# A change to a kernel

A Trainium2 kernel in raw Bass. Each change is traced through the code before it is run; then its result is given, and at the end why.

## The inputs

From the reference program:

~~~python
kernel_name = 'mk_adj_resnorm_d1_adj_r2_9a4d7a'
_drawn_inputs = setup_inputs
def setup_inputs(seed: int=0):
    np.random.seed(seed)
    _w = jnp.asarray
    def _rec_inputs():
        import jax
        import jax.numpy as jnp
        _gk = jax.random.key(seed)
        x = -0.0005207 + 1.001 * jax.random.normal(jax.random.fold_in(_gk, 1), (8, 1024, 64), jnp.float32)
        _a = jax.random.bernoulli(jax.random.fold_in(_gk, 2), 0.0078125, (1024, 1024))
        _a = jnp.logical_or(_a, jnp.swapaxes(_a, -1, -2))
        _a = jnp.logical_or(_a, jnp.eye(1024, dtype=bool))
        _af = _a.astype(jnp.float32)
        _af = _af * jax.random.uniform(jax.random.fold_in(_gk, 3), (1024, 1024), jnp.float32, 0.05, 1)
        adj = _af
        return (x, adj)
    x, adj = _rec_inputs()
    def _L0_gnn_setup():
        import jax, jax.numpy as jnp
        import numpy as np
        B, N, C_IN, C_OUT = (16, 1024, 64, 64)
        key = jax.random.key(seed)
        ks = jax.random.split(key, 7)
        scale = 1.0 / np.sqrt(C_IN)
        return {'x': jax.random.normal(ks[0], (B, N, C_IN), dtype=jnp.float32), 'adj': jax.random.uniform(ks[1], (N, N), dtype=jnp.float32), 'Wq': jax.random.normal(ks[2], (C_OUT, C_IN), dtype=jnp.float32) * scale, 'bq': jax.random.normal(ks[3], (C_OUT,), dtype=jnp.float32) * scale, 'Wk': jax.random.normal(ks[4], (C_OUT, C_IN), dtype=jnp.float32) * scale, 'bk': jax.random.normal(ks[5], (C_OUT,), dtype=jnp.float32) * scale, 'Wv': jax.random.normal(ks[6], (C_OUT, C_IN), dtype=jnp.float32) * scale}
    _L0_gnn_all = _L0_gnn_setup()
    _L0_gnn_in = {k: v for k, v in _L0_gnn_all.items() if k in ('Wq', 'bq', 'Wk', 'bk', 'Wv')}
    del _L0_gnn_all
    return {'x': x, 'adj': adj, 'L0_gnn_Wq': _L0_gnn_in['Wq'], 'L0_gnn_bq': _L0_gnn_in['bq'], 'L0_gnn_Wk': _L0_gnn_in['Wk'], 'L0_gnn_bk': _L0_gnn_in['bk'], 'L0_gnn_Wv': _L0_gnn_in['Wv']}
def setup_inputs(seed=0):
    import zlib
    import numpy as np
    out = dict(_drawn_inputs(seed))
    spreads = {}
    factors = {}
    for name, (base, spread) in spreads.items():
        noise = np.random.default_rng([zlib.crc32(name.encode()), seed]).standard_normal(out[name].shape)
        drawn = base * np.exp(spread * noise) if base else spread * noise
        out[name] = jnp.asarray(drawn.astype(out[name].dtype))
    for name, factor in factors.items():
        out[name] = (out[name] * factor).astype(out[name].dtype)
    return out
~~~

## The kernel

This version passes the check below. Lines that stand in the diff are not repeated here, as marked.

~~~python
from contextlib import ExitStack
import concourse.bass as bass
from concourse import mybir
F32 = mybir.dt.float32
F32R = mybir.dt.float32r
ALU = mybir.AluOpType
ACT = mybir.ActivationFunctionType
AX_X = mybir.AxisListType.X
B, N, C = 8, 1024, 64
P = 128
NCH = N // P
BANK = 512
HALVES = N // BANK
STEPS = NCH // 2
# ... lines 15 to 26 stand in the diff
            return ctx.enter_context(nc.sbuf_tensor(name, shape, dt))
        def pb(name, shape):
# ... lines 29 to 44 stand in the diff
        adj_raw = sb("adj_raw", [P, RAW_ADJ, NCH * P])
        adj_high = sb("adj_high", [P, ADJ_BUFS, NCH * P], F32R)
        adj_low = sb("adj_low", [P, ADJ_BUFS, NCH * P], F32R)
        ax = sb("ax", [P, NCH, B * C])
        ax_scaled = sb("ax_scaled", [P, 2, NCH, C])
        probs = sb("probs", [P, 2, NCH, N])
        neg_max = sb("neg_max", [P, 2, NCH])
        sums = sb("sums", [P, 2, NCH])
        recip = sb("recip", [P, 2, NCH])
        agg = sb("agg", [P, N])
        y = sb("y", [P, NCH, C])
        cent = sb("cent", [P, NCH, C])
        square = sb("square", [P, NCH, C])
        normed = sb("normed", [P, NCH, C])
        y_sum = sb("y_sum", [P, NCH])
        neg_mean = sb("neg_mean", [P, NCH])
        sq_sum = sb("sq_sum", [P, NCH])
        var_eps = sb("var_eps", [P, NCH])
        rstd = sb("rstd", [P, NCH])
        neg_half = sb("neg_half", [P, NCH])
        start_mark = sb("start_mark", [P, 16])
        scores = [pb(f"scores{i}", [P, N]) for i in range(SCORE_BUFS)]
        acc = pb("acc", [P, N])
        misc = pb("misc", [P, N])
        w_landed = sem("w_landed")
        x_landed = sem("x_landed")
        xn_landed = [sem(f"xn_landed{i}") for i in range(4)]
        adj_landed = [sem(f"adj_landed{i}") for i in range(RAW_ADJ)]
        out_stored = sem("out_stored")
        q_projected = sem("q_projected")
        k_projected = sem("k_projected")
        scores_ready = sem("scores_ready")
        ax_ready = sem("ax_ready")
        aggregated = sem("aggregated")
        mixed = sem("mixed")
        w_rounded = sem("w_rounded")
        x_rounded = sem("x_rounded")
        xn_rounded = sem("xn_rounded")
        adj_rounded = sem("adj_rounded")
        q_rounded = sem("q_rounded")
        k_rounded = sem("k_rounded")
        exp_done = sem("exp_done")
        agg_copied = sem("agg_copied")
        w_split = sem("w_split")
        q_split = sem("q_split")
        k_split_done = sem("k_split_done")
        max_done = sem("max_done")
        ax_copied = sem("ax_copied")
        recip_done = sem("recip_done")
        residual_added = sem("residual_added")
        summed = sem("summed")
        mean_done = sem("mean_done")
# ... lines 97 to 102 stand in the diff
        xn_split_g = sem("xn_split_g")
        adj_split = sem("adj_split")
        ax_divided = sem("ax_divided")
        centered = sem("centered")
        squared = sem("squared")
        normalized = sem("normalized")
        XN_PARTS = len(xn_landed)
        XN_K = NCH // XN_PARTS
        FROM_ONE = (k_split_done, residual_added, agg_copied, scores_ready, mixed, centered,
                    aggregated, normalized, out_stored)
        def after(count):
            return count + 1
        def exp_count(batch, chunks):
            return batch * NCH + (chunks + SCORE_BUFS)
        def ax_count(group):
            return group + (1 + Y_BANKS)
        block = ctx.enter_context(nc.Block())
        @block.sync
        def _(sp):
            def load_x(batch):
                for half in range(2):
                    sp.dma_start(x_raw[half * C:(half + 1) * C, :], xT[batch]).then_inc(x_landed, 16)
            def load_adj(j):
                if j >= RAW_ADJ:
                    sp.wait_ge(adj_split, j - RAW_ADJ + 1)
                sp.dma_start(adj_raw[:, j % RAW_ADJ, :], adjT[j]).then_inc(adj_landed[j % RAW_ADJ], 16)
            load_x(0)
# ... lines 130 to 173 stand in the diff
                for s in range(2):
                    j = 2 * u + s
# ... lines 176 to 185 stand in the diff
                pe.wait_ge(adj_split, group + 1)
                pe.wait_ge(ax_copied, group + 1)
# ... lines 188 to 193 stand in the diff
                    last = nc.tensor.matmul(rows, b[:, ms], xn_high[:, k, :], start=False,
                                            stop=(k == NCH - 1))
                last.then_inc(ax_ready, 1)
            def aggregate(b, par, u):
                if u == 0:
                    pe.wait_ge(ax_divided, b + 1)
                    pe.wait_ge(exp_done, exp_count(b, NCH))
                    pe.wait_ge(agg_copied, after(b))
                for h in range(HALVES):
                    for s in range(2):
                        last = nc.tensor.matmul(
                            acc[s * C:(s + 1) * C, h * BANK:(h + 1) * BANK],
                            ax_scaled[:, par, 2 * u + s, :],
                            probs[:, par, 2 * u + s, h * BANK:(h + 1) * BANK],
                            start=(u == 0), stop=(u == STEPS - 1))
                last.then_inc(aggregated, 1)
            def mix(b):
# ... lines 211 to 281 stand in the diff
                for s in range(2):
                    j = 2 * u + s
                    act.wait_ge(max_done, batch * NCH + (j + 1))
# ... lines 285 to 344 stand in the diff
                    dve.wait_ge(scores_ready, after(batch * NCH + (j + 1)))
                    nc.vector.tensor_reduce(neg_max[:, par, j:j + 1], scores[s][:, :], AX_X, ALU.max,
                                            negate=True).then_inc(max_done, 1)
            def reciprocals(batch, par):
                dve.wait_ge(exp_done, exp_count(batch, NCH))
                nc.vector.reciprocal(recip[:, par, :], sums[:, par, :]).then_inc(recip_done, 1)
            def residual_and_mean(b):
                dve.wait_ge(mixed, after(b + 1))
                dve.wait_ge(centered, after(b))
                nc.vector.tensor_tensor(y[:, :, :], misc[:, :].rearrange("p (k c) -> p k c", k=NCH)[:, :, 0:C],
                                        x_nodes[:, :, bass.ds(b * C, C)], ALU.add).then_inc(residual_added, 1)
                dve.wait_ge(residual_added, after(b + 1))
                nc.vector.tensor_reduce(y_sum[:, :], y[:, :, :], AX_X, ALU.add).then_inc(summed, 1)
                dve.wait_ge(summed, b + 1)
                nc.vector.tensor_scalar(neg_mean[:, :], y_sum[:, :], -1.0 / C, None, ALU.mult).then_inc(mean_done, 1)
            def inverse_deviation(b):
                dve.wait_ge(squared, b + 1)
# ... lines 362 to 400 stand in the diff
                pool.wait_ge(x_rounded, batch + 1)
                nc.gpsimd.tensor_tensor(x_split[C:P, :], x_raw[C:P, :], bits(x_split[C:P, :]),
                                        ALU.subtract).then_inc(x_split_done, 1)
                pool.wait_ge(x_split_done, batch + 1)
            def divide_ax(b, par):
                pool.wait_ge(recip_done, b + 1)
                nc.gpsimd.tensor_tensor(ax_scaled[:, par, :, :], ax[:, :, bass.ds(b * C, C)],
                                        recip[:, par, :].unsqueeze(2).broadcast_to([P, NCH, C]),
                                        ALU.mult).then_inc(ax_divided, 1)
            def center_and_square(b):
                pool.wait_ge(mean_done, b + 1)
                pool.wait_ge(normalized, after(b))
                nc.gpsimd.tensor_tensor(cent[:, :, :], y[:, :, :],
                                        neg_mean[:, :].unsqueeze(2).broadcast_to([P, NCH, C]),
                                        ALU.add).then_inc(centered, 1)
                pool.wait_ge(centered, after(b + 1))
                nc.gpsimd.tensor_tensor(square[:, :, :], cent[:, :, :], cent[:, :, :], ALU.mult).then_inc(squared, 1)
            def normalize(b):
                pool.wait_ge(var_done, b + 1)
                nc.gpsimd.tensor_tensor(rstd[:, :], var_eps[:, :], neg_half[:, :], ALU.pow).then_inc(rstd_done, 1)
                pool.wait_ge(rstd_done, b + 1)
                pool.wait_ge(out_stored, after(b * 16))
                nc.gpsimd.tensor_tensor(normed[:, :, :], cent[:, :, :],
                                        rstd[:, :].unsqueeze(2).broadcast_to([P, NCH, C]),
# ... lines 425 to 477 stand in the diff
            for name, a in arrays.items()]
    out = nc.dram_tensor("out", (B, P, NCH * C), F32, kind="ExternalOutput").ap()
    gnn_resnorm_kernel(nc, *args, out)
    r = run_bass_kernel_spmd(nc, [arrays], core_ids=[0])
    got = r.results[0]["out"]
    return laid(got.reshape(B, P, NCH, C).transpose(0, 2, 1, 3).reshape(B, N, C))
~~~

## The check

Each version is built for the chip and then run in the instruction-level simulator with its race detector on. The run must end, and the outputs must be finite and agree with the reference within bounds. A version can fail by a data race, a semaphore race, a deadlock, NaN or inf, wrong values, a read of memory that it has not written, or a refusal by the build. The simulator fills memory that was never written with NaN and refuses most reads of bytes that still belong to an earlier tile.

## Change 1, to the kernel above

~~~diff
--- before.py
+++ after.py
@@ -15,12 +15,13 @@
 EPS = 1e-5
 SCORE_BUFS = 2
 Y_BANKS = 2
-RAW_ADJ = 4
+RAW_ADJ = 2
 ADJ_BUFS = 2
 HEAD = 2
+LOOPED = B - HEAD - 2
 def bits(ap):
     return ap.bitcast(F32)
-def gnn_resnorm_kernel(nc: bass.Bass, xT, xn, adjT, wqT, bq, wkT, bk, wvT, out):
+def gnn_resnorm_kernel(nc: bass.Bass, xT, xn, adjT, w_all, out):
     ctx = ExitStack()
     with ctx:
         def sb(name, shape, dt=F32):
@@ -29,16 +30,17 @@
             return ctx.enter_context(nc.psum_tensor(name, shape, F32))
         def sem(name):
             return ctx.enter_context(nc.semaphore(name))
-        w_raw = sb("w_raw", [P, 2, P])
+        weights = sb("weights", [P, 3 * P + 2])
+        w_raw = weights[:, 0:2 * P].rearrange("p (w c) -> p w c", w=2)
+        wv = weights[:, 2 * P:3 * P]
+        bias = weights[:, 3 * P:3 * P + 2]
         w_high = sb("w_high", [P, 2, P], F32R)
         w_low = sb("w_low", [P, 2, P], F32R)
-        wv = sb("wv", [P, P])
-        bias = sb("bias", [P, 2])
         x_raw = sb("x_raw", [P, N])
         x_split = sb("x_split", [P, N], F32R)
-        q_high = sb("q_high", [P, N], F32R)
-        q_low = sb("q_low", [P, N], F32R)
-        k_split = sb("k_split", [P, N], F32R)
+        q_high = sb("q_high", [P, 2, N], F32R)
+        q_low = sb("q_low", [P, 2, N], F32R)
+        k_split = sb("k_split", [P, 2, N], F32R)
         x_nodes = sb("x_nodes", [P, NCH, B * C])
         xn_high = sb("xn_high", [P, NCH, B * C], F32R)
         xn_low = sb("xn_low", [P, NCH, B * C], F32R)
@@ -97,6 +99,7 @@
         var_summed = sem("var_summed")
         var_done = sem("var_done")
         rstd_done = sem("rstd_done")
+        xn_rounded_v = sem("xn_rounded_v")
         xn_split_v = sem("xn_split_v")
         constant_set = sem("constant_set")
         x_split_done = sem("x_split_done")
@@ -130,44 +133,41 @@
             for part in range(XN_PARTS):
                 ks = slice(part * XN_K, (part + 1) * XN_K)
                 sp.dma_start(x_nodes[:, ks, :], xn[:, ks, :]).then_inc(xn_landed[part], 16)
-            for j in range(RAW_ADJ):
+            for j in range(NCH):
                 load_adj(j)
-            for b in range(1, HEAD + 1):
-                sp.wait_ge(x_split_done, b)
-                load_x(b)
-            for j in range(RAW_ADJ, NCH):
-                load_adj(j)
+                x_ahead = {1: 1, 3: 2, 5: 3}.get(j)
+                if x_ahead:
+                    sp.wait_ge(x_split_done, x_ahead)
+                    load_x(x_ahead)
             def store(b):
                 sp.wait_ge(normalized, after(b + 1))
                 sp.dma_start(out[b], normed[:, :, :]).then_inc(out_stored, 16)
-            with sp.Fori(0, (B - HEAD) // 2) as i:
+            with sp.Fori(0, LOOPED // 2) as i:
                 for par in range(2):
                     b = i * 2 + par
-                    sp.wait_ge(x_split_done, b + HEAD + 1)
-                    load_x((b + HEAD + 1) % B)
+                    sp.wait_ge(x_split_done, b + HEAD + 2)
+                    load_x(b + HEAD + 2)
                     store(b)
-            for b in range(B - HEAD, B):
+            for b in range(LOOPED, B):
                 store(b)
             sp.wait_ge(out_stored, after(16 * B))
-            sp.wait_ge(x_landed, 32 * (B + 1))
         @block.tensor
         def _(pe):
-            def project(batch):
+            def project(batch, w):
                 pe.wait_ge(x_split_done, batch + 1)
-                for w, done in ((0, q_projected), (1, k_projected)):
-                    for h in range(HALVES):
-                        if w == 0:
-                            pe.wait_ge(k_split_done, after(batch * HALVES))
-                        else:
-                            pe.wait_ge(q_split, batch * HALVES + (h + 1))
-                        cols = slice(h * BANK, (h + 1) * BANK)
-                        nc.tensor.matmul(misc[:, cols], w_high[:, w, :], x_split[:, cols],
-                                         start=True, stop=False)
-                        nc.tensor.matmul(misc[:, cols], w_low[:, w, :], x_split[:, cols],
-                                         start=False, stop=True).then_inc(done, 1)
+                for h in range(HALVES):
                     if w == 0:
-                        yield
-            def score(batch, u):
+                        pe.wait_ge(k_split_done, after(batch * HALVES))
+                        done = q_projected
+                    else:
+                        pe.wait_ge(q_split, batch * HALVES + (h + 1))
+                        done = k_projected
+                    cols = slice(h * BANK, (h + 1) * BANK)
+                    nc.tensor.matmul(misc[:, cols], w_high[:, w, :], x_split[:, cols],
+                                     start=True, stop=False)
+                    nc.tensor.matmul(misc[:, cols], w_low[:, w, :], x_split[:, cols],
+                                     start=False, stop=True).then_inc(done, 1)
+            def score(batch, par, u):
                 if u == 0:
                     pe.wait_ge(q_split, batch * HALVES + HALVES)
                     pe.wait_ge(k_split_done, after(batch * HALVES + HALVES))
@@ -176,10 +176,10 @@
                     pe.wait_ge(exp_done, exp_count(batch, j + 1 - SCORE_BUFS))
                     for h in range(HALVES):
                         cols = slice(h * BANK, (h + 1) * BANK)
-                        keys = k_split[:, j * P:(j + 1) * P]
-                        nc.tensor.matmul(scores[s][:, cols], keys, q_high[:, cols],
+                        keys = k_split[:, par, j * P:(j + 1) * P]
+                        nc.tensor.matmul(scores[s][:, cols], keys, q_high[:, par, cols],
                                          start=True, stop=False)
-                        last = nc.tensor.matmul(scores[s][:, cols], keys, q_low[:, cols],
+                        last = nc.tensor.matmul(scores[s][:, cols], keys, q_low[:, par, cols],
                                                 start=False, stop=True)
                     last.then_inc(scores_ready, 1)
             def adj_times_x(group, u):
@@ -188,6 +188,12 @@
                 rows = acc[:, (u % Y_BANKS) * BANK:(u % Y_BANKS + 1) * BANK]
                 a, b = adj_high[:, u % ADJ_BUFS, :], adj_low[:, u % ADJ_BUFS, :]
                 for k in range(NCH):
+                    if group == 0 and k % XN_K == 0:
+                        part = k // XN_K
+                        if part < XN_PARTS // 2:
+                            pe.wait_ge(xn_split_v, part + 1)
+                        else:
+                            pe.wait_ge(xn_split_g, part + 1 - XN_PARTS // 2)
                     ms = slice(k * P, (k + 1) * P)
                     nc.tensor.matmul(rows, a[:, ms], xn_high[:, k, :], start=(k == 0), stop=False)
                     nc.tensor.matmul(rows, a[:, ms], xn_low[:, k, :], start=False, stop=False)
@@ -211,71 +217,71 @@
                 pe.wait_ge(agg_copied, after(b + 1))
                 for k in range(NCH):
                     last = nc.tensor.matmul(misc[:, k * P:(k + 1) * P], agg[:, k * P:(k + 1) * P],
-                                            wv[:, :], start=True, stop=True)
+                                            wv, start=True, stop=True)
                 last.then_inc(mixed, 1)
             pe.wait_ge(w_split, 1)
-            with pe.Fori(0, HEAD) as b:
-                for _ in project(b):
-                    pass
-                score(b, 0)
-                pe.wait_ge(xn_split_v, 2)
-                pe.wait_ge(xn_split_g, 2)
+            project(0, 0)
+            project(0, 1)
+            score(0, 0, 0)
+            score(0, 0, 1)
+            for b in range(HEAD):
                 for u in range(STEPS):
                     adj_times_x(b * STEPS + u, u)
-                    if u + 1 < STEPS:
-                        score(b, u + 1)
+                    if u == 0:
+                        project(b + 1, 0)
+                    if u == 1:
+                        project(b + 1, 1)
+                    ahead = b * STEPS + u + 2
+                    if ahead < HEAD * STEPS:
+                        score(ahead // STEPS, ahead // STEPS, ahead % STEPS)
             pe.wait_ge(ax_copied, ax_count(NCH - 1))
-            with pe.Fori(0, (B - HEAD) // 2) as i:
+            def batch(b, par, scoring, projecting):
+                pe.wait_ge(residual_added, after(b))
+                for u in range(STEPS):
+                    aggregate(b, par, u)
+                    if projecting and u == 0:
+                        project(b + HEAD + 1, 0)
+                    if projecting and u == 1:
+                        project(b + HEAD + 1, 1)
+                    if scoring and u < STEPS - 1:
+                        score(b + HEAD, par, u)
+                if projecting:
+                    pe.wait_ge(k_split_done, after((b + HEAD + 2) * HALVES))
+                mix(b)
+                if scoring:
+                    score(b + HEAD, par, STEPS - 1)
+            with pe.Fori(0, LOOPED // 2) as i:
                 for par in range(2):
-                    b = i * 2 + par
-                    pe.wait_ge(residual_added, after(b))
-                    projection = project(b + HEAD)
-                    next(projection)
-                    aggregate(b, par, 0)
-                    for _ in projection:
-                        pass
-                    aggregate(b, par, 1)
-                    score(b + HEAD, 0)
-                    aggregate(b, par, 2)
-                    score(b + HEAD, 1)
-                    aggregate(b, par, 3)
-                    score(b + HEAD, 2)
-                    pe.wait_ge(k_split_done, after((b + HEAD + 1) * HALVES))
-                    mix(b)
-                    score(b + HEAD, 3)
-            for b in range(B - HEAD, B):
-                for u in range(STEPS):
-                    aggregate(b, b % 2, u)
-                pe.wait_ge(residual_added, after(b))
-                mix(b)
+                    batch(i * 2 + par, par, True, True)
+            for b in range(LOOPED, B):
+                batch(b, b % 2, b + HEAD < B, b + HEAD + 1 < B)
         @block.scalar
         def _(act):
-            for w, (mat, vec) in enumerate(((wqT, bq), (wkT, bk))):
-                for r in range(2):
-                    for c in range(2):
-                        act.dma_start(w_raw[r * C:(r + 1) * C, w, c * C:(c + 1) * C], mat).then_inc(w_landed, 16)
-                    act.dma_start(bias[r * C:(r + 1) * C, w:w + 1], vec).then_inc(w_landed, 16)
-            for r in range(2):
-                for c in range(2):
-                    act.dma_start(wv[r * C:(r + 1) * C, c * C:(c + 1) * C], wvT).then_inc(w_landed, 16)
-            def round_x(batch, first=False):
+            act.dma_start(weights[:, :], w_all).then_inc(w_landed, 16)
+            def round_x(batch):
                 act.wait_ge(x_landed, batch * 32 + 32)
-                if not first:
+                if not isinstance(batch, int) or batch > 0:
                     act.wait_ge(k_projected, batch * HALVES)
                 nc.scalar.activation(x_split[:, :], x_raw[:, :], ACT.Copy).then_inc(x_rounded, 1)
-            def round_q(batch):
+            def round_q(batch, par):
                 for h in range(HALVES):
                     cols = slice(h * BANK, (h + 1) * BANK)
                     act.wait_ge(q_projected, batch * HALVES + (h + 1))
-                    act.wait_ge(scores_ready, after(batch * NCH))
-                    nc.scalar.activation(q_high[:, cols], misc[:, cols], ACT.Identity,
+                    if not isinstance(batch, int) or batch > 1:
+                        act.wait_ge(scores_ready, after((batch - 1) * NCH))
+                    nc.scalar.activation(q_high[:, par, cols], misc[:, cols], ACT.Identity,
                                          bias=bias[:, 0:1]).then_inc(q_rounded, 1)
-            def round_k(batch):
+            def round_k(batch, par):
                 for h in range(HALVES):
                     cols = slice(h * BANK, (h + 1) * BANK)
                     act.wait_ge(k_projected, batch * HALVES + (h + 1))
-                    nc.scalar.activation(k_split[:, cols], misc[:, cols], ACT.Identity,
+                    nc.scalar.activation(k_split[:, par, cols], misc[:, cols], ACT.Identity,
                                          bias=bias[:, 1:2]).then_inc(k_rounded, 1)
+            def round_adj(group):
+                act.wait_ge(adj_landed[group % RAW_ADJ], 16 * (group // RAW_ADJ + 1))
+                act.wait_ge(ax_copied, group + 1)
+                nc.scalar.activation(adj_high[:, group % ADJ_BUFS, :], adj_raw[:, group % RAW_ADJ, :],
+                                     ACT.Copy).then_inc(adj_rounded, 1)
             def exps(batch, par, u, aggregating=None):
                 if aggregating is not None:
                     act.wait_ge(aggregated, after(aggregating * STEPS + (u + 1)))
@@ -285,60 +291,73 @@
                     nc.scalar.activation(probs[:, par, j, :], scores[s][:, :], ACT.Exp,
                                          bias=neg_max[:, par, j:j + 1],
                                          accum_out=sums[:, par, j:j + 1]).then_inc(exp_done, 1)
-            act.wait_ge(w_landed, 16 * 16)
-            nc.scalar.activation(w_high[:, :, :], w_raw[:, :, :], ACT.Copy).then_inc(w_rounded, 1)
-            round_x(0, first=True)
-            for part in range(XN_PARTS):
+            act.wait_ge(w_landed, 16)
+            nc.scalar.activation(w_high[:, :, :], w_raw, ACT.Copy).then_inc(w_rounded, 1)
+            round_x(0)
+            round_q(0, 0)
+            round_k(0, 0)
+            for part in range(XN_PARTS // 2, XN_PARTS):
                 act.wait_ge(xn_landed[part], 16)
                 ks = slice(part * XN_K, (part + 1) * XN_K)
                 nc.scalar.activation(xn_high[:, ks, :], x_nodes[:, ks, :], ACT.Copy).then_inc(xn_rounded, 1)
-            with act.Fori(0, HEAD) as b:
-                round_q(b)
-                round_k(b)
+            round_adj(0)
+            exps(0, 0, 0)
+            round_x(1)
+            round_adj(1)
+            exps(0, 0, 1)
+            for b in range(HEAD):
                 for u in range(STEPS):
-                    act.wait_ge(adj_landed[u], b * 16 + 16)
-                    act.wait_ge(ax_copied, b * STEPS + (u + 1))
-                    nc.scalar.activation(adj_high[:, u % ADJ_BUFS, :], adj_raw[:, u, :],
-                                         ACT.Copy).then_inc(adj_rounded, 1)
-                    exps(b, b, u)
+                    if b * STEPS + u + 2 < NCH:
+                        round_adj(b * STEPS + u + 2)
+                    if u == 0:
+                        round_q(b + 1, (b + 1) % 2)
                     if u == 1:
-                        round_x(b + 1)
-            with act.Fori(0, (B - HEAD) // 2) as i:
+                        round_k(b + 1, (b + 1) % 2)
+                    if u == 2:
+                        round_x(b + 2)
+                    ahead = b * STEPS + u + 2
+                    if ahead < HEAD * STEPS:
+                        exps(ahead // STEPS, ahead // STEPS, ahead % STEPS)
+            def batch(b, par, scoring, projecting, splitting):
+                for u in range(STEPS):
+                    if projecting and u == 0:
+                        round_q(b + HEAD + 1, 1 - par)
+                    if projecting and u == 1:
+                        round_k(b + HEAD + 1, 1 - par)
+                    if splitting and u == 2:
+                        round_x(b + HEAD + 2)
+                    if u == STEPS - 1:
+                        act.wait_ge(aggregated, after(b * STEPS + STEPS))
+                        act.wait_ge(mixed, after(b))
+                        nc.scalar.activation(agg[:, :], acc[:, :], ACT.Copy).then_inc(agg_copied, 1)
+                    if scoring and u < STEPS - 1:
+                        exps(b + HEAD, par, u, b)
+                if scoring:
+                    exps(b + HEAD, par, STEPS - 1, b)
+            with act.Fori(0, LOOPED // 2) as i:
                 for par in range(2):
-                    b = i * 2 + par
-                    round_q(b + HEAD)
-                    round_k(b + HEAD)
-                    exps(b + HEAD, par, 0, b)
-                    round_x(b + HEAD + 1)
-                    exps(b + HEAD, par, 1, b)
-                    act.wait_ge(aggregated, after(b * STEPS + STEPS))
-                    act.wait_ge(mixed, after(b))
-                    nc.scalar.activation(agg[:, :], acc[:, :], ACT.Copy).then_inc(agg_copied, 1)
-                    exps(b + HEAD, par, 2, b)
-                    exps(b + HEAD, par, 3, b)
-            for b in range(B - HEAD, B):
-                act.wait_ge(aggregated, after(b * STEPS + STEPS))
-                act.wait_ge(mixed, after(b))
-                nc.scalar.activation(agg[:, :], acc[:, :], ACT.Copy).then_inc(agg_copied, 1)
+                    batch(i * 2 + par, par, True, True, True)
+            for b in range(LOOPED, B):
+                batch(b, b % 2, b + HEAD < B, b + HEAD + 1 < B, b + HEAD + 2 < B)
         @block.vector
         def _(dve):
             starts = [exp_done] * SCORE_BUFS + [ax_copied] * Y_BANKS + list(FROM_ONE)
             for n, semaphore in enumerate(starts):
                 nc.vector.memset(start_mark[:, n:n + 1], 0.0).then_inc(semaphore, 1)
-            def split_q(batch):
+            def split_q(batch, par):
                 for h in range(HALVES):
                     cols = slice(h * BANK, (h + 1) * BANK)
                     dve.wait_ge(q_rounded, batch * HALVES + (h + 1))
                     nc.vector.scalar_tensor_tensor(
-                        out=q_low[:, cols], in0=misc[:, cols], scalar=bias[:, 0:1],
-                        in1=bits(q_high[:, cols]), op0=ALU.add, op1=ALU.subtract).then_inc(q_split, 1)
-            def split_k(batch):
+                        out=q_low[:, par, cols], in0=misc[:, cols], scalar=bias[:, 0:1],
+                        in1=bits(q_high[:, par, cols]), op0=ALU.add, op1=ALU.subtract).then_inc(q_split, 1)
+            def split_k(batch, par):
                 for h in range(HALVES):
                     cols = slice(h * BANK, (h + 1) * BANK)
                     dve.wait_ge(k_rounded, batch * HALVES + (h + 1))
                     nc.vector.scalar_tensor_tensor(
-                        out=k_split[C:P, cols], in0=misc[C:P, cols], scalar=bias[C:P, 1:2],
-                        in1=bits(k_split[C:P, cols]), op0=ALU.add, op1=ALU.subtract).then_inc(k_split_done, 1)
+                        out=k_split[C:P, par, cols], in0=misc[C:P, cols], scalar=bias[C:P, 1:2],
+                        in1=bits(k_split[C:P, par, cols]), op0=ALU.add, op1=ALU.subtract).then_inc(k_split_done, 1)
             def maxima(batch, par, u):
                 for s in range(2):
                     j = 2 * u + s
@@ -362,39 +381,61 @@
                 nc.vector.tensor_reduce(sq_sum[:, :], square[:, :, :], AX_X, ALU.add).then_inc(var_summed, 1)
                 dve.wait_ge(var_summed, b + 1)
                 nc.vector.tensor_scalar(var_eps[:, :], sq_sum[:, :], 1.0 / C, EPS, ALU.mult, ALU.add).then_inc(var_done, 1)
+            def split_x(batch):
+                dve.wait_ge(x_rounded, batch + 1)
+                nc.vector.tensor_tensor(x_split[C:P, :], x_raw[C:P, :], bits(x_split[C:P, :]),
+                                        ALU.subtract).then_inc(x_split_done, 1)
             dve.wait_ge(w_rounded, 1)
-            nc.vector.tensor_tensor(w_low[:, :, :], w_raw[:, :, :], bits(w_high[:, :, :]), ALU.subtract).then_inc(w_split, 1)
+            nc.vector.tensor_tensor(w_low[:, :, :], w_raw, bits(w_high[:, :, :]), ALU.subtract).then_inc(w_split, 1)
+            split_x(0)
             for part in range(XN_PARTS // 2):
-                dve.wait_ge(xn_rounded, part + 1)
                 ks = slice(part * XN_K, (part + 1) * XN_K)
+                dve.wait_ge(xn_landed[part], 16)
+                nc.vector.tensor_copy(xn_high[:, ks, :], x_nodes[:, ks, :]).then_inc(xn_rounded_v, 1)
+                dve.wait_ge(xn_rounded_v, part + 1)
                 nc.vector.tensor_tensor(xn_low[:, ks, :], x_nodes[:, ks, :], bits(xn_high[:, ks, :]),
                                         ALU.subtract).then_inc(xn_split_v, 1)
-            with dve.Fori(0, HEAD) as b:
-                split_q(b)
-                split_k(b)
+                if part == 0:
+                    split_q(0, 0)
+                    split_k(0, 0)
+            maxima(0, 0, 0)
+            split_x(1)
+            maxima(0, 0, 1)
+            for b in range(HEAD):
                 for u in range(STEPS):
-                    maxima(b, b, u)
-                    dve.wait_ge(ax_ready, b * STEPS + (u + 1))
-                    nc.vector.tensor_copy(ax[:, b * STEPS + u, :],
+                    group = b * STEPS + u
+                    dve.wait_ge(ax_ready, group + 1)
+                    nc.vector.tensor_copy(ax[:, group, :],
                                           acc[:, (u % Y_BANKS) * BANK:(u % Y_BANKS + 1) * BANK]).then_inc(ax_copied, 1)
-            reciprocals(0, 0)
-            with dve.Fori(0, (B - HEAD) // 2) as i:
+                    if u == 0:
+                        split_q(b + 1, (b + 1) % 2)
+                    if u == 1:
+                        split_k(b + 1, (b + 1) % 2)
+                    if u == 2:
+                        split_x(b + 2)
+                    ahead = group + 2
+                    if ahead < HEAD * STEPS:
+                        maxima(ahead // STEPS, ahead // STEPS, ahead % STEPS)
+                    if ahead == HEAD * STEPS - 1:
+                        reciprocals(0, 0)
+            def batch(b, par, scoring, projecting, following):
+                if following:
+                    reciprocals(b + 1, 1 - par)
+                for u in range(STEPS):
+                    if projecting and u == 0:
+                        split_q(b + HEAD + 1, 1 - par)
+                    if projecting and u == 1:
+                        split_k(b + HEAD + 1, 1 - par)
+                    if u == STEPS - 1:
+                        residual_and_mean(b)
+                    if scoring:
+                        maxima(b + HEAD, par, u)
+                inverse_deviation(b)
+            with dve.Fori(0, LOOPED // 2) as i:
                 for par in range(2):
-                    b = i * 2 + par
-                    split_q(b + HEAD)
-                    split_k(b + HEAD)
-                    reciprocals(b + 1, 1 - par)
-                    maxima(b + HEAD, par, 0)
-                    maxima(b + HEAD, par, 1)
-                    maxima(b + HEAD, par, 2)
-                    residual_and_mean(b)
-                    maxima(b + HEAD, par, 3)
-                    inverse_deviation(b)
-            for b in range(B - HEAD, B):
-                if b + 1 < B:
-                    reciprocals(b + 1, (b + 1) % 2)
-                residual_and_mean(b)
-                inverse_deviation(b)
+                    batch(i * 2 + par, par, True, True, True)
+            for b in range(LOOPED, B):
+                batch(b, b % 2, b + HEAD < B, b + HEAD + 1 < B, b + 1 < B)
         @block.gpsimd
         def _(pool):
             def split_x(batch):
@@ -425,53 +466,46 @@
                                         ALU.mult).then_inc(normalized, 1)
             nc.gpsimd.memset(neg_half[:, :], -0.5).then_inc(constant_set, 1)
             pool.wait_ge(constant_set, 1)
-            split_x(0)
             for part in range(XN_PARTS // 2, XN_PARTS):
-                pool.wait_ge(xn_rounded, part + 1)
+                pool.wait_ge(xn_rounded, part + 1 - XN_PARTS // 2)
                 ks = slice(part * XN_K, (part + 1) * XN_K)
                 nc.gpsimd.tensor_tensor(xn_low[:, ks, :], x_nodes[:, ks, :], bits(xn_high[:, ks, :]),
                                         ALU.subtract).then_inc(xn_split_g, 1)
-            with pool.Fori(0, HEAD) as b:
-                for u in range(STEPS):
-                    pool.wait_ge(adj_rounded, b * STEPS + (u + 1))
-                    nc.gpsimd.tensor_tensor(adj_low[:, u % ADJ_BUFS, :], adj_raw[:, u, :],
-                                            bits(adj_high[:, u % ADJ_BUFS, :]), ALU.subtract).then_inc(adj_split, 1)
-                    if u == 1:
-                        pool.wait_ge(adj_split, b * STEPS + (u + 1))
-                        split_x(b + 1)
+            for j in range(NCH):
+                pool.wait_ge(adj_rounded, j + 1)
+                nc.gpsimd.tensor_tensor(adj_low[:, j % ADJ_BUFS, :], adj_raw[:, j % RAW_ADJ, :],
+                                        bits(adj_high[:, j % ADJ_BUFS, :]), ALU.subtract).then_inc(adj_split, 1)
             pool.wait_ge(ax_copied, ax_count(NCH - 1))
             divide_ax(0, 0)
-            with pool.Fori(0, (B - HEAD) // 2) as i:
-                for par in range(2):
-                    b = i * 2 + par
+            def batch(b, par, splitting, following):
+                if following:
                     pool.wait_ge(aggregated, after(b * STEPS))
                     divide_ax(b + 1, 1 - par)
+                if splitting:
                     pool.wait_ge(ax_divided, b + 2)
-                    split_x(b + HEAD + 1)
-                    center_and_square(b)
-                    normalize(b)
-            for b in range(B - HEAD, B):
-                if b + 1 < B:
-                    pool.wait_ge(aggregated, after(b * STEPS))
-                    divide_ax(b + 1, (b + 1) % 2)
+                    split_x(b + HEAD + 2)
                 center_and_square(b)
                 normalize(b)
+            with pool.Fori(0, LOOPED // 2) as i:
+                for par in range(2):
+                    batch(i * 2 + par, par, True, True)
+            for b in range(LOOPED, B):
+                batch(b, b % 2, b + HEAD + 2 < B, b + 1 < B)
 def kernel(x, adj, L0_gnn_Wq, L0_gnn_bq, L0_gnn_Wk, L0_gnn_bk, L0_gnn_Wv):
     import numpy as np
     import concourse.bacc as bacc
     from concourse.bass_utils import run_bass_kernel_spmd
     def laid(a):
         return np.ascontiguousarray(a)
+    def twice(a):
+        return np.tile(a, (2, 2))
     x, adj = np.asarray(x), np.asarray(adj)
     arrays = {
         "xT": laid(x.transpose(0, 2, 1)),
         "xn": laid(x.reshape(B, NCH, P, C).transpose(2, 1, 0, 3).reshape(P, NCH, B * C)),
         "adjT": laid(adj.reshape(NCH, P, NCH, P).transpose(0, 3, 2, 1).reshape(NCH, P, NCH * P)),
-        "wqT": laid(np.asarray(L0_gnn_Wq).T),
-        "bq": laid(np.asarray(L0_gnn_bq).reshape(C, 1)),
-        "wkT": laid(np.asarray(L0_gnn_Wk).T),
-        "bk": laid(np.asarray(L0_gnn_bk).reshape(C, 1)),
-        "wvT": laid(np.asarray(L0_gnn_Wv).T),
+        "w_all": laid(np.hstack([twice(np.asarray(w).T) for w in (L0_gnn_Wq, L0_gnn_Wk, L0_gnn_Wv)]
+                                + [np.tile(np.asarray(v).reshape(C, 1), (2, 1)) for v in (L0_gnn_bq, L0_gnn_bk)])),
     }
     nc = bacc.Bacc("TRN2", target_bir_lowering=False, num_devices=1)
     args = [nc.dram_tensor(name, a.shape, mybir.dt.from_np(a.dtype), kind="ExternalInput").ap()
~~~

### Trace

1. The hunks in order:
 - Constants: `RAW_ADJ` 4 to 2, `LOOPED` = 4. One `w_all` input replaces five.
 - SBUF: one `weights` [128, 386] with views `w_raw`, `wv`, `bias`; `q_high`, `q_low`, `k_split` gain two slots.
 - Semaphores: `xn_rounded_v` is new; `adj_landed` shrinks to two.
 - sync: x loads sit between adj loads; the loop loads `b + 4`; the final `x_landed` wait goes.
 - tensor: head unrolled, scores two steps ahead, projection one batch earlier (`b + 3` during batch `b`), xn waits inside group 0.
 - scalar: `round_q`/`round_k` take a slot; xn parts 2 and 3 only; `round_adj` hoisted.
 - vector: rounds xn parts 0 and 1 itself, does `split_x` for batches 0 to 3, gets `batch`.
 - gpsimd: `split_x` for batches 4 to 7 only.
 - host: `w_all` built with `twice`.

2. Space, per partition. weights 1544, w_high and w_low 2048, x_raw and x_split 8192, q/k 24576, x_nodes and its two splits 49152, adj 24576, ax 16384, ax_scaled 4096, probs 65536, agg 4096, y to normed 8192, small ones 448. The sum is 208840 bytes. The Trainium skill's SBUF page gives about 208 KiB usable, 212992 bytes, so about 4 KiB is left.

3. Weights. Three 128-column tiles plus two bias columns make 386. `twice(W.T)` equals the four quadrant copies formerly loaded; biases tile to 128 rows. One DMA raises `w_landed` to 16, and `act.wait_ge(w_landed, 16)` matches. DVE reads `w_raw` after `w_rounded`, and `bias` after `q_rounded`; PE reads `wv` far downstream of both. Every view has its writer.

4. Is `x_split_done` now a semaphore with two unordered producers? DVE makes counts 1 to 4. Pool's first, `split_x(4)`, waits `x_rounded >= 5`; ACT's `round_x(4)` waits `x_landed >= 160`; SP issues `load_x(4)` only after `wait_ge(x_split_done, b + HEAD + 2)` = 4 at b=0. DVE's last increment therefore precedes pool's first. Later pool counts follow in the same chain.

5. x buffers. `load_x(1)` waits count 1, `load_x(2)` count 2, `load_x(3)` count 3, so `x_raw` is free each time. `round_x(n)` waits `k_projected >= 2n`, so the PE has read all of `x_split` for n-1. The last trip, b=3, loads batch 7 after count 7. The removed `x_landed` end wait is covered by `round_x(7)` waiting 256.

6. Adjacency with two raw slots. `load_adj(j)` waits `adj_split >= j-1`, so adj j-2 has been read by both ACT and pool. Waits on `adj_landed[j%2]` are 16, 16, 32, 32 and so on up to 64, with only one DMA in flight per semaphore. `round_adj(g)` waits `ax_copied >= g+1`; with two marks, group g-2 has left `adj_high[g%2]` and `adj_low[g%2]`.

7. Does interleaving on SP deadlock the head? Start: ACT rounds x(0), q(0), k(0), xn 2 and 3, adj(0), then exps(0,0), which needs `maxima(0,0,0)`; DVE gets there after xn parts 0 and 1. PE's `score(0,0,1)` needs exp j=0, already ahead of everything else blocking. SP at j=1 needs count 1, made by the early DVE `split_x(0)`. `split_x(1)` needs `round_x(1)`, after exps(0,0). PE then runs group 0.
 At b=0,u=1, `round_adj(3)` needs group 1 copied and adj 3 loaded (`adj_split` 2); both come first. At u=2, `round_adj(4)` needs load 4, behind SP's wait for count 2: done. SP's j=5 wait needs count 3, `split_x(2)`, which needs `round_x(2)` after `round_adj(4)`; that uses load 4 only, issued before. `round_adj(6)` at b=1,u=0 then has load 6 available. No cycle.

8. xn readiness. Parts are two chunks each. PE at k=0 and 2 waits `xn_split_v` 1 and 2; at k=4 and 6 waits `xn_split_g` 1 and 2. Pool waits `xn_rounded` 1 and 2, matching ACT's two increments. DVE puts `wait_ge(xn_rounded_v, part + 1)` between its copy and its subtract, one of the cures that the Trainium skill's vector page names for a same-engine read after write. `tensor_copy` converts fp32 to the F32R destination as the ACT copy did; whether the rounding is identical is not shown, but `xn_low` is taken from the stored high part, so a difference in the rounding is compensated.

9. q/k slots. `round_q(n)` for n>1 waits `scores_ready >= 1 + 8(n-1)`: all scores through n-2, the last user of that parity. `round_k` follows on ACT. During batch b the PE scores b+2 from slot par while b+3 goes into `1 - par`. Head: `round_q(2, 0)` waits 9, reached at PE's `score(0,0,3)`. Closed by `act.wait_ge(scores_ready, after((batch - 1) * NCH))`.

10. misc banks. `project(n, 0)` waits all k splits of n-1; `project(n, 1)` half h waits q_split of that half. `mix(b)` waits `after((b + 4) * 2)`, i.e. splits through b+3, just projected. The next batch opens with `residual_added >= b+1`, so the sum of the earlier mix has been read. For b=5 to 7 nothing is projected after batch 4's wait. ACT and DVE touch a bank only after the PE's increment, and in turn.

11. Middle trip, b=2. PE: agg0, project q(5), score(4,0), agg1, project k, score 1, agg2, score 2, agg3, mix, score 3. ACT: q(5), exps 0, k(5), exps 1, x(6), exps 2, agg copy, exps 3. DVE: reciprocals(3), q, max0, k, max1, max2, residual, max3, inverse. Each consumer follows its producers in compatible order: mix needs the ACT copy, which needs agg3 only; residual needs mix and center(1). Pool divides ax(3), splits x(6), centers b=2. `split_x(6)` needs `round_x(6)` after project k(5), ahead of any dependence on center(2). No loop of waits appears.

12. Parity reuse. `exps(b+2, par, u)` waits the aggregated step u of b, freeing `probs`; `sums` was read by reciprocals(b), before the division which that aggregation awaited. `divide_ax(b+1)` waits `aggregated >= 1 + 4b`, so aggregate(b-1) is finished with that `ax_scaled` slot. `reciprocals(0, 0)` comes at group 5, after exps(0,3).

13. Last trips. Batch 4 projects 7 and scores 6; batch 5 scores 7; 6 and 7 neither project nor score. All four engines use the same conditions: `b + HEAD < B`, `b + HEAD + 1 < B`. The projections 0 to 2 in the head plus 3 to 7 make eight. acc: PE waits `ax_copied >= 10`, eight copies plus two marks, before aggregating. `out_stored` ends at 129, as SP awaits.

14. New operands: DVE `split_x` has both inputs and output from partition 64 and in SBUF, so the quadrant hazard does not arise. The [P, 2, N] slices keep partitions in dim 0.

15. No fault stands. The riskiest new access is the early projection overwriting `q_high`/`k_split`, closed by the `scores_ready` wait in step 9; next is the shared `x_split_done`, closed in step 4. Remaining doubt is in builder handling of the F32R copy and in the small SBUF margin. The forecast is a pass.

Verdict before the run: it passes the check (chance of passing: 88 in 100).

### Result

The version passed the check.

## Why change 1 passed

A near version deadlocked:

~~~text
DeadlockException: Deadlock detected!
simulate(): machine quiescent with 54 timeline(s) still parked — deadlock:
  core 0 I-1330: parked on SemWait { wait: SyncWait { sync_type: semaphore, id: 119, ant_name: Some("q_rounded"), wait_mode: sem_ge_imm, wait_value: Some(3), wait_reg: None }, receive_overhead_ns: 7 }
  core 0 I-1651: parked on SemWait { wait: SyncWait { sync_type: semaphore, id: 118, ant_name: Some("adj_rounded"), wait_mode: sem_ge_imm, wait_value: Some(3), wait_reg: None }, receive_overhead_ns: 35 }
[cut]
~~~

From that version to this one:

~~~diff
--- before.py
+++ after.py
@@ -404,4 +404,8 @@
             for b in range(HEAD):
                 for u in range(STEPS):
+                    group = b * STEPS + u
+                    dve.wait_ge(ax_ready, group + 1)
+                    nc.vector.tensor_copy(ax[:, group, :],
+                                          acc[:, (u % Y_BANKS) * BANK:(u % Y_BANKS + 1) * BANK]).then_inc(ax_copied, 1)
                     if u == 0:
                         split_q(b + 1, (b + 1) % 2)
@@ -410,8 +414,4 @@
                     if u == 2:
                         split_x(b + 2)
-                    group = b * STEPS + u
-                    dve.wait_ge(ax_ready, group + 1)
-                    nc.vector.tensor_copy(ax[:, group, :],
-                                          acc[:, (u % Y_BANKS) * BANK:(u % Y_BANKS + 1) * BANK]).then_inc(ax_copied, 1)
                     ahead = group + 2
                     if ahead < HEAD * STEPS:
~~~

The easiest place to break is the first head trip, b = 0, u = 0. ACT runs `round_adj(2)` before `round_q(1, 1)`. `round_adj(2)` holds at `act.wait_ge(ax_copied, group + 1)`, that is 3: two from the `Y_BANKS` marks and one from DVE's copy of group 0. DVE must make that copy before it waits on anything ACT does later. In the passing version it does: `dve.wait_ge(ax_ready, group + 1)` and the `tensor_copy` stand ahead of `split_q(b + 1, (b + 1) % 2)`, and PE's `adj_times_x` for group 0 needs nothing that ACT does from `round_adj(2)` on.

The near version put `split_q` first. DVE waited there for `q_rounded` at 1 * HALVES + 1 = 3, the value on which I-1330 is parked. ACT's `round_q(1, 1)` lay behind `round_adj(2)`, which lay behind DVE's later copy: a cycle. I-1651, parked on `adj_rounded` at 3, is likely Pool's j = 2 wait, starved by the same `round_adj(2)`. ACT's own parked wait is cut from the message.

The rule comes from the code: each engine works through its own stream in order, so two engines must meet their mutual waits in compatible order.

The trace in hindsight. The forecast was right. Step 7 bears most on it, but it goes from the start and group 0 to b=0,u=1 and skips u = 0, where ACT's `round_adj(2)` needs DVE's copy and DVE's `split_q` needs ACT's later `round_q`. Its "No cycle" is true, yet the deciding order was never traced.

These sentences of the trace are false, and none changes the forecast. Step 10: "The next batch opens with residual_added >= b+1". After `mix(b)` the next batch is b + 1, and `pe.wait_ge(residual_added, after(b))` then gives b + 2; the conclusion stands. Step 11: the ACT copy does not need "agg3 only"; it also holds at `act.wait_ge(mixed, after(b))`, the mix of the batch before, and stands behind `exps` 2 in ACT's stream, and both come earlier. Step 13: "All four engines use the same conditions" holds for PE, ACT and DVE only; Pool uses neither of the two quoted, but `b + HEAD + 2 < B` and `b + 1 < B`, which match ACT's `round_x` and DVE's `reciprocals`. The byte sum of step 2 recounts to 208840.

The result settles the doubts of step 15: the build accepted the space and the F32R copy, and the values agreed in the simulator. It settles nothing about the chip.

To carry over. When work is hoisted between engines in an unrolled pipeline, write out each engine's order for the very first trip and check that a copy which frees a buffer comes before any wait on something that the engine waiting for that buffer does later, behind its own wait.
